# A change to a kernel

A Trainium2 kernel in Tile. Each change is traced through the code before it is run; then its result is given, and at the end why.

## The inputs

The reference program's inputs, by name, type and shape:

~~~text
x: float32 [16, 1024, 32, 32]
L0_conv_w_conv1: float32 [256, 1024]
L0_conv_bn1_s: float32 [256]
L0_conv_bn1_b: float32 [256]
L0_conv_wq: float32 [256, 256]
L0_conv_bnq_s: float32 [256]
L0_conv_bnq_b: float32 [256]
L0_conv_wk: float32 [256, 256]
L0_conv_bnk_s: float32 [256]
L0_conv_bnk_b: float32 [256]
L0_conv_wv: float32 [256, 256]
L0_conv_bnv_s: float32 [256]
L0_conv_bnv_b: float32 [256]
L0_conv_pos_h: float32 [256, 3, 1]
L0_conv_pos_w: float32 [256, 1, 3]
L0_conv_bnatt_s: float32 [256]
L0_conv_bnatt_b: float32 [256]
L0_conv_w_conv3: float32 [1024, 256]
L0_conv_bn3_s: float32 [1024]
L0_conv_bn3_b: float32 [1024]
L1_conv_w1: float32 [256, 1024, 1, 1]
L1_conv_w2: float32 [256, 256, 3, 3]
L1_conv_w3: float32 [1024, 256, 1, 1]
L1_conv_g1: float32 [256]
L1_conv_b1: float32 [256]
L1_conv_m1: float32 [256]
L1_conv_v1: float32 [256]
L1_conv_g2: float32 [256]
L1_conv_b2: float32 [256]
L1_conv_m2: float32 [256]
L1_conv_v2: float32 [256]
L1_conv_g3: float32 [1024]
L1_conv_b3: float32 [1024]
L1_conv_m3: float32 [1024]
L1_conv_v3: float32 [1024]
~~~

## The kernel

This version passes the check below.

~~~python
from contextlib import ExitStack
import concourse.bass as bass
import concourse.tile as tile
from concourse import mybir
from concourse._compat import with_exitstack
from concourse.ap import AP
F32 = mybir.dt.float32
AF = mybir.ActivationFunctionType
ALU = mybir.AluOpType
AX = mybir.AxisListType
P = 128
B, C, H, W = 16, 1024, 32, 32
HW = H * W
WID = 256
NC = C // P
NW = WID // P
HALF = HW // 2
HROWS = H // 2
KK = 9
HEAD_DIM = 8
EPS = 1e-5
RELU = AF.Relu
AHEAD = 4
CHUNKS = 12
EARLY = CHUNKS - 8
NJ = 4
JROWS = H // NJ
JPIX = JROWS * W
PW = W + 2
HALO = (JROWS + 2) * PW
NPOS = 4
G = P // HEAD_DIM
NH = NW * G
NU = 4
NT = H // 2
TILES = NT * NT
_PARAMS = [
    ("L0_conv_bn1_s", NW), ("L0_conv_bn1_b", NW),
    ("L0_conv_bnq_s", NW), ("L0_conv_bnq_b", NW),
    ("L0_conv_bnk_s", NW), ("L0_conv_bnk_b", NW),
    ("L0_conv_bnv_s", NW), ("L0_conv_bnv_b", NW),
    ("L0_conv_bnatt_s", NW), ("L0_conv_bnatt_b", NW),
    ("L0_conv_bn3_s", NC), ("L0_conv_bn3_b", NC),
    ("L1_conv_g1", NW), ("L1_conv_g2", NW), ("L1_conv_g3", NC),
    ("L1_conv_b1", NW), ("L1_conv_b2", NW), ("L1_conv_b3", NC),
    ("L1_conv_m1", NW), ("L1_conv_m2", NW), ("L1_conv_m3", NC),
    ("L1_conv_v1", NW), ("L1_conv_v2", NW), ("L1_conv_v3", NC),
    ("L0_conv_pos_h", 3 * NW), ("L0_conv_pos_w", 3 * NW),
]
_COL = {}
_NPAR = 0
for _n, _k in _PARAMS:
    _COL[_n] = _NPAR
    _NPAR += _k
_NBN = NW + NW + NC
@with_exitstack
def sa_bottleneck_kernel(ctx: ExitStack, tc: tile.TileContext, x, w1t, wqkvt, w3t, u1t, u2t, u3t, params, out):
    nc = tc.nc
    ctx.enter_context(tc.manual_schedule())
    const = ctx.enter_context(tc.tile_pool(name="const", bufs=1))
    wpool = ctx.enter_context(tc.tile_pool(name="wpool", bufs=3))
    xpool = ctx.enter_context(tc.tile_pool(name="xpool", bufs=CHUNKS))
    hpool = ctx.enter_context(tc.tile_pool(name="hpool", bufs=3))
    apool = ctx.enter_context(tc.tile_pool(name="apool", bufs=1))
    ppool = ctx.enter_context(tc.tile_pool(name="ppool", bufs=4))
    zpool = ctx.enter_context(tc.tile_pool(name="zpool", bufs=1))
    psum = ctx.enter_context(tc.tile_pool(name="psum", bufs=4, space=bass.MemoryType.PSUM))
    dram = ctx.enter_context(tc.tile_pool(name="dram", bufs=1, space=bass.MemoryType.DRAM))
    xs, xr = {}, {}
    def load_x(b, c):
        if b < B:
            t = xpool.tile([P, HW], F32, tag="x", name=f"x_{b}_{c}")
            (nc.scalar if b < AHEAD else nc.gpsimd).dma_start(t, x[b, c * P : (c + 1) * P, :])
            xs[b, c] = t
    def load_residual(b, c):
        if b < B:
            t = xpool.tile([P, HW], F32, tag="x", name=f"r_{b}_{c}")
            nc.gpsimd.dma_start(t, x[b, c * P : (c + 1) * P, :])
            xr[b, c] = t
    par = const.tile([P, _NPAR], F32, tag="par", name="par")
    nc.scalar.dma_start(par, params)
    uw = dram.tile([NU, P, NW, NU, WID], F32, tag="uw", name="uw")
    ws = dram.tile([2, P, NW, C], F32, tag="ws", name="ws")
    queue, ready = [], []
    def fetch(name, b):
        t = wpool.tile([P, 2048], F32, tag="w", name=f"{name}_{b}")
        if name[0] == "U":
            i = int(name[1])
            nc.sync.dma_start(t, uw[i].rearrange("p m j o -> p (m j o)"))
            ready.append((name, b, t.rearrange("p (m j o) -> p m j o", m=NW, j=NU)))
            return
        if name in ("w3", "u3"):
            nc.sync.dma_start(t, ws[name == "u3"].rearrange("p n o -> p (n o)"))
            ready.append((name, b, t.rearrange("p (n o) -> p n o", n=NW)))
            return
        src, n = {"w1": (w1t, WID), "wqkv": (wqkvt, 3 * WID), "u1": (u1t, WID)}[name]
        chunks = src.shape[0] // P
        view = t[:, : chunks * n].rearrange("p (c n) -> p c n", n=n)
        src = src.rearrange("(c p) n -> p c n", p=P)
        if b == 0 and name == "w1":
            for c in range(chunks):
                nc.sync.dma_start(view[:, c], src[:, c])
        else:
            nc.sync.dma_start(view, src)
        ready.append((name, b, view))
    def more_weights():
        if queue:
            fetch(*queue.pop(0))
    def take(name, b):
        at, of, t = ready.pop(0)
        assert (at, of) == (name, b), (at, of, name, b)
        return t
    def col(name, j, n=1):
        return par[:, _COL[name] + j : _COL[name] + j + n]
    def bn_block(name):
        return par[:, _COL[name] : _COL[name] + _NBN]
    bn_inv = const.tile([P, _NBN], F32, tag="bn_inv", name="bn_inv")
    bn_sh = const.tile([P, _NBN], F32, tag="bn_sh", name="bn_sh")
    bn_a = const.tile([P, _NBN], F32, tag="bn_a", name="bn_a")
    bn_r = const.tile([P, _NBN], F32, tag="bn_r", name="bn_r")
    bn_t = const.tile([P, _NBN], F32, tag="bn_t", name="bn_t")
    nc.vector.tensor_scalar(bn_a, bn_block("L1_conv_v1"), EPS, None, ALU.add)
    nc.scalar.activation(bn_r, bn_a, AF.Sqrt)
    nc.vector.reciprocal(bn_t, bn_r)
    nc.vector.tensor_mul(bn_t, bn_t, bn_a)
    nc.vector.tensor_add(bn_t, bn_t, bn_r)
    nc.vector.tensor_scalar(bn_t, bn_t, 0.5, None, ALU.mult)
    nc.vector.reciprocal(bn_r, bn_t)
    nc.vector.tensor_mul(bn_inv, bn_r, bn_block("L1_conv_g1"))
    nc.vector.tensor_mul(bn_t, bn_inv, bn_block("L1_conv_m1"))
    nc.vector.tensor_sub(bn_sh, bn_block("L1_conv_b1"), bn_t)
    members = const.tile([P, G], F32, tag="members", name="members")
    nc.gpsimd.memset(members, 1.0)
    for base, sign in ((0, 1), (HEAD_DIM - 1, -1)):
        nc.gpsimd.affine_select(
            out=members,
            in_=members,
            compare_op=ALU.is_ge,
            fill=0.0,
            base=base,
            pattern=[[-sign * HEAD_DIM, G]],
            channel_multiplier=sign,
        )
    offsets = const.tile([P, NW, NPOS], F32, tag="offsets", name="offsets")
    pos = const.tile([P, NW, G, NPOS], F32, tag="pos", name="pos")
    for n in range(NW):
        for half, name in enumerate(("L0_conv_pos_h", "L0_conv_pos_w")):
            nc.vector.tensor_tensor(
                offsets[:, n, 2 * half : 2 * half + 2],
                col(name, 3 * n, 2),
                col(name, 3 * n + 2).to_broadcast([P, 2]),
                ALU.subtract,
            )
        nc.vector.tensor_tensor(
            pos[:, n],
            members.unsqueeze(2).to_broadcast([P, G, NPOS]),
            offsets[:, n].unsqueeze(1).to_broadcast([P, G, NPOS]),
            ALU.mult,
        )
    ones = const.tile([P, P], F32, tag="ones", name="ones")
    nc.gpsimd.memset(ones, 1.0)
    eye = const.tile([P, P], F32, tag="eye", name="eye")
    nc.gpsimd.affine_select(
        out=eye, in_=ones, compare_op=ALU.is_equal, fill=0.0, base=0, pattern=[[-1, P]], channel_multiplier=1
    )
    def temporary(name):
        return ppool.tile([P, 2 * HW], F32, tag="t", name=name)
    def scaled_weights():
        scales = (col("L0_conv_bn3_s", 0, NC), bn_inv[:, 2 * NW : 2 * NW + NC])
        diags, scaled = [], []
        for scale in scales:
            diag = temporary("diag")[:, :C]
            nc.vector.tensor_tensor(
                diag.rearrange("p (o m) -> p o m", m=P),
                eye.unsqueeze(1).to_broadcast([P, NC, P]),
                scale.unsqueeze(2).to_broadcast([P, NC, P]),
                ALU.mult,
            )
            diags.append(diag)
        for src in (w3t, u3t):
            t = temporary("scaled").rearrange("p (n o) -> p n o", n=NW)
            nc.sync.dma_start(t, src.rearrange("(n p) o -> p n o", p=P))
            scaled.append(t)
        yield
        for which in range(2):
            row = psum.tile([P, C], F32, tag="ps", name="row")
            for half in range(2):
                nc.tensor.matmul(
                    row[:, halves(half)], ones, diags[which][:, halves(half)], start=True, stop=True
                )
            for n in range(NW):
                t = scaled[which][:, n, :]
                nc.vector.tensor_tensor(t, t, row, ALU.mult)
            nc.sync.dma_start(ws[which], scaled[which])
    def winograd_weights():
        n = 3 * WID
        for m in range(NW):
            first, second, third, fourth = (temporary("g") for _ in range(4))
            g = first[:, :n], first[:, n : 2 * n], second[:, :n]
            mid = second[:, n : 2 * n], third[:, :n]
            s, t = third[:, n : 2 * n], fourth[:, :n]
            def spread(g, dst, n):
                nc.vector.tensor_add(s[:, :n], g[0], g[2])
                nc.vector.tensor_scalar(t[:, :n], g[1], 0.5, None, ALU.mult)
                for to, op in zip(dst, (ALU.add, ALU.subtract)):
                    nc.vector.scalar_tensor_tensor(to, s[:, :n], 0.5, t[:, :n], ALU.mult, op)
            for i in range(3):
                nc.sync.dma_start(g[i], u2t[m * P : (m + 1) * P, i * n : (i + 1) * n])
            spread(g, mid, n)
            for i, row in enumerate((g[0], mid[0], mid[1], g[2])):
                u = xpool.tile([P, HW], F32, tag="x", name="u").rearrange("p (j o) -> p j o", j=NU)
                row = row.rearrange("p (j o) -> p j o", j=3)
                spread([row[:, j, :] for j in range(3)], (u[:, 1, :], u[:, 2, :]), WID)
                nc.vector.tensor_copy(u[:, 0, :], row[:, 0, :])
                nc.vector.tensor_copy(u[:, 3, :], row[:, 2, :])
                nc.sync.dma_start(uw[i][:, m], u)
    pads = []
    for name in ("kp", "vh"):
        t = const.tile([P, NW, H + 2, PW], F32, tag=name, name=name)
        nc.gpsimd.memset(t, 0.0)
        pads.append(t)
    kp, vh = pads
    def inside(t, n):
        return t[:, n, 1 : 1 + H, 1 : 1 + W]
    def rows(ap):
        return ap.rearrange("p (r w) -> p r w", w=W)
    def halves(half):
        return slice(half * HALF, (half + 1) * HALF)
    def reduce_conv(chunk, wt, evict, done=True):
        ps = [psum.tile([P, HW], F32, tag="ps", name="ps") for _ in range(NW)]
        for c in range(NC):
            src = chunk(c)
            for n in range(NW):
                for half in range(2):
                    nc.tensor.matmul(
                        ps[n][:, halves(half)],
                        wt[:, c, n * P : (n + 1) * P],
                        src[:, halves(half)],
                        start=(c == 0),
                        stop=(c == NC - 1),
                    )
            if c == NC - 1:
                for n in range(NW):
                    evict(n, ps[n])
                if done:
                    more_weights()
            yield c
    class Expand:
        def __init__(self, b, shift):
            self.b, self.shift, self.ahead = b, shift, []
        def seed(self):
            ps = psum.tile([P, HW], F32, tag="ps", name="ps")
            nc.scalar.activation(ps, xr[self.b, len(self.ahead)], AF.Identity)
            self.ahead.append(ps)
        def chunks(self, wt, src, then):
            for o in range(NC):
                ps = self.ahead[o]
                for half in range(2):
                    for n in range(NW):
                        nc.tensor.matmul(
                            ps[:, halves(half)],
                            wt[:, n, o * P : (o + 1) * P],
                            src[:, n, halves(half)],
                            start=False,
                            stop=(n == NW - 1),
                            skip_group_check=True,
                        )
                (self.seed if o + 2 < NC else then)()
                nc.scalar.activation(xr[self.b, o], ps, RELU, bias=self.shift(o), scale=1.0)
                if o == NC - 1:
                    more_weights()
                yield o
    def nothing():
        pass
    def first_conv(b, w1, done=True):
        h = hpool.tile([P, NW, HW], F32, tag="h", name=f"h_{b}")
        def evict(n, ps):
            nc.scalar.activation(
                h[:, n, :], ps, RELU, bias=col("L0_conv_bn1_b", n), scale=col("L0_conv_bn1_s", n)
            )
        hidden[b] = h
        yield from reduce_conv(lambda c: xs.pop((b, c)), w1, evict, done)
    hidden, projected, attended = {}, {}, {}
    def by_quarter(name, width, per):
        t = dram.tile([NJ, NW, P * per // HEAD_DIM, width], F32, tag=name, name=name)
        return t.rearrange("j n c w -> n c j w"), t.rearrange("j n (g d) w -> (j n g) (d w)", d=per)
    def project(b, wqkv, done=True):
        h = hidden.pop(b)
        def conv(which, n):
            ps = psum.tile([P, HW], F32, tag="ps", name="ps")
            at = which * WID + n * P
            for half in range(2):
                for m in range(NW):
                    nc.tensor.matmul(
                        ps[:, halves(half)],
                        wqkv[:, m, at : at + P],
                        h[:, m, halves(half)],
                        start=(m == 0),
                        stop=(m == NW - 1),
                    )
            return ps
        def norm(dst, src, name, n, func):
            nc.scalar.activation(
                dst, src, func,
                bias=col(f"L0_conv_{name}_b", n), scale=col(f"L0_conv_{name}_s", n),
            )
        def halo(name, which, func, pad):
            t = apool.tile([P, HEAD_DIM, HALO], F32, tag=name, name=f"{name}_{b}")
            moved[name] = t.rearrange("p d (r w) -> p d r w", w=PW)
            room, back = by_quarter(name, HALO, HEAD_DIM)
            for n in range(NW):
                norm(inside(pad, n), rows(conv(which, n)), name, n, func)
                block = pad[:, n]
                nc.sync.dma_start(
                    room[n], AP(block.tensor, block.offset, [block.ap[0], [JROWS * PW, NJ], [1, HALO]])
                )
                if n == NW - 1:
                    nc.gpsimd.dma_start(t.rearrange("p d w -> p (d w)"), back)
                yield name, n
        moved = projected[b] = {}
        yield from halo("bnk", 1, RELU, kp)
        q = ppool.tile([P, NW, HW], F32, tag="t", name=f"q_{b}")
        moved["q"] = apool.tile([P, HEAD_DIM, JPIX], F32, tag="qc", name=f"qc_{b}")
        room, back = by_quarter("q", JPIX, HEAD_DIM)
        for n in range(NW):
            norm(q[:, n, :], conv(0, n), "bnq", n, RELU)
            nc.sync.dma_start(room[n], q[:, n, :].rearrange("p (j w) -> p j w", j=NJ))
            if n == NW - 1:
                nc.gpsimd.dma_start(moved["q"].rearrange("p d w -> p (d w)"), back)
            yield "q", n
        for at in halo("bnv", 2, AF.Identity, vh):
            if at[1] == 0:
                ps = psum.tile([P, HW], F32, tag="ps", name="ps")
                for half in range(2):
                    for n in range(NW):
                        nc.tensor.matmul(
                            ps[n * G * NPOS : (n + 1) * G * NPOS, halves(half)],
                            pos[:, n].rearrange("p g t -> p (g t)"),
                            q[:, n, halves(half)],
                            start=True,
                            stop=True,
                        )
                by_offset = ppool.tile([P, 2 * HW], F32, tag="t", name="by_offset")[:, :HW]
                nc.scalar.activation(by_offset, ps, AF.Identity)
                pc = apool.tile([P, NPOS, JPIX], F32, tag="pc", name=f"pc_{b}")
                room, back = by_quarter("pos", JPIX, NPOS)
                by_offset = by_offset.rearrange("p (j w) -> p j w", j=NJ)
                for n in range(NW):
                    nc.sync.dma_start(room[n], by_offset[n * G * NPOS : (n + 1) * G * NPOS])
                nc.gpsimd.dma_start(pc.rearrange("p t w -> p (t w)"), back)
                moved["pos"] = pc
            elif done:
                more_weights()
            yield at
    def by_row(t):
        return t.rearrange("p d (r w) -> p d r w", w=W)
    def logits(b):
        qc, kc, pc = (projected[b][name] for name in ("q", "bnk", "pos"))
        e = apool.tile([P, KK, JPIX], F32, tag="e", name=f"e_{b}")
        for k in range(KK):
            i, j = divmod(k, 3)
            t = ppool.tile([P, HEAD_DIM, JPIX], F32, tag="t", name="prod")
            nc.vector.tensor_tensor(
                by_row(t), by_row(qc), kc[:, :, i : i + JROWS, j : j + W], ALU.mult
            )
            yield 2.3
            nc.vector.tensor_add(t[:, 0:4], t[:, 0:4], t[:, 4:8])
            nc.vector.tensor_add(t[:, 0:2], t[:, 0:2], t[:, 2:4])
            nc.vector.tensor_add(e[:, k, :], t[:, 0], t[:, 1])
            yield 2.4
        by_tap = e.rearrange("p (i j) n -> p i j n", i=3)
        shape = [P, 2, 3, JPIX]
        part = by_tap[:, 0:2]
        nc.vector.tensor_tensor(part, part, pc[:, 0:2].unsqueeze(2).to_broadcast(shape), ALU.add)
        shape = [P, 3, 2, JPIX]
        part = by_tap[:, :, 0:2]
        nc.vector.tensor_tensor(part, part, pc[:, 2:4].unsqueeze(1).to_broadcast(shape), ALU.add)
        yield 3.5
        def tree(op, dst):
            t = ppool.tile([P, 2 * HW], F32, tag="t", name="tree")[:, :HW]
            t = t.rearrange("p (k n) -> p k n", k=4)
            nc.vector.tensor_tensor(t, e[:, 0:4, :], e[:, 4:8, :], op)
            nc.vector.tensor_tensor(t[:, 0:2, :], t[:, 0:2, :], t[:, 2:4, :], op)
            nc.vector.tensor_tensor(dst, t[:, 0, :], t[:, 1, :], op)
            nc.vector.tensor_tensor(dst, dst, e[:, 8, :], op)
        mx = apool.tile([P, JPIX], F32, tag="mx", name="mx")
        tree(ALU.max, mx)
        yield 2.7
        nc.vector.tensor_tensor(e, e, mx.unsqueeze(1).to_broadcast([P, KK, JPIX]), ALU.subtract)
        yield 2.6
        yield None
        nc.scalar.activation(e, e, AF.Exp)
        yield 3.0
        se = apool.tile([P, JPIX], F32, tag="mx", name="se")
        tree(ALU.add, se)
        nc.vector.reciprocal(se, se)
        yield 3.9
        weights_of[b] = e, se
    weights_of = {}
    def weighted(b):
        e, se = weights_of.pop(b)
        vc = projected.pop(b)["bnv"]
        acc = ppool.tile([P, HEAD_DIM, JPIX], F32, tag="t", name="acc")
        def term(k, dst):
            i, j = divmod(k, 3)
            nc.vector.tensor_tensor(
                by_row(dst),
                rows(e[:, k, :]).unsqueeze(1).to_broadcast([P, HEAD_DIM, JROWS, W]),
                vc[:, :, i : i + JROWS, j : j + W],
                ALU.mult,
            )
        term(0, acc)
        yield 2.3
        for k in range(1, KK):
            t = ppool.tile([P, HEAD_DIM, JPIX], F32, tag="t", name="term")
            term(k, t)
            yield 2.3
            nc.vector.tensor_add(acc, acc, t)
            yield 2.3
        nc.vector.tensor_mul(acc, acc, se.unsqueeze(1).to_broadcast([P, HEAD_DIM, JPIX]))
        a = hpool.tile([P, NW, HW], F32, tag="h", name=f"a_{b}")
        room, back = by_quarter("a", JPIX, HEAD_DIM)
        nc.sync.dma_start(back, acc.rearrange("p d w -> p (d w)"))
        for n in range(NW):
            nc.gpsimd.dma_start(a[:, n, :].rearrange("p (j w) -> p j w", j=NJ), room[n])
        attended[b] = a
        side.ready[b] = side.vector + 2.3 + RELAY
        yield 2.3
    def finish_attended(b):
        if b in relu_done:
            return
        relu_done.add(b)
        for n in range(NW):
            nc.scalar.activation(
                attended[b][:, n, :], attended[b][:, n, :], RELU,
                bias=col("L0_conv_bnatt_b", n), scale=col("L0_conv_bnatt_s", n),
            )
    relu_done = set()
    def attend(b):
        yield from logits(b)
        yield from weighted(b)
    def last_conv(b):
        return Expand(b, lambda o: col("L0_conv_bn3_b", o))
    def reduce_one(b):
        def evict(n, ps):
            nc.scalar.activation(
                inside(vh, n), rows(ps), RELU, bias=bn_sh[:, n : n + 1], scale=bn_inv[:, n : n + 1]
            )
        yield from reduce_conv(lambda c: xr[b, c], take("u1", b), evict)
    def transform(b):
        SIGNS = ((0, 2, ALU.subtract), (1, 2, ALU.add), (2, 1, ALU.subtract), (1, 3, ALU.subtract))
        for i0, i1, op in SIGNS:
            t = zpool.tile([P, NW, NT, PW], F32, tag="tv", name="tv")
            nc.vector.tensor_tensor(
                t, vh[:, :, i0 : i0 + 2 * NT - 1 : 2, :], vh[:, :, i1 : i1 + 2 * NT - 1 : 2, :], op
            )
            v = ppool.tile([P, NU, NW, TILES], F32, tag="t", name="v")
            for j, (j0, j1, opj) in enumerate(SIGNS):
                nc.vector.tensor_tensor(
                    v[:, j].rearrange("p n (r w) -> p n r w", w=NT),
                    t[:, :, :, j0 : j0 + 2 * NT - 1 : 2],
                    t[:, :, :, j1 : j1 + 2 * NT - 1 : 2],
                    opj,
                )
            yield v
    def winograd_conv(b, forms, early):
        h2 = hpool.tile([P, NW, HW], F32, tag="h", name=f"h2_{b}")
        hidden_one[b] = h2
        image = h2.rearrange("p n (r two w) -> p two (n r) w", two=2, w=W)
        even, odd = ([image[:, parity, :, at::2] for at in range(2)] for parity in range(2))
        us, sums, firsts, diffs = {}, {}, {}, {}
        def small(name):
            return zpool.tile([P, NW * TILES], F32, tag=name, name=name, bufs=2)
        def by_tile(ap):
            return ap.rearrange("p (r w) -> p r w", w=NT)
        def products(i, j, at, start):
            if i not in us:
                us[i] = take(f"U{i}", b), early.pop(0)
                sums[i] = psum.tile([P, 2, NW * TILES], F32, tag="ps", name="ps")
            u, v = us[i]
            for n in range(NW):
                for m in range(NW):
                    nc.tensor.matmul(
                        sums[i][:, at, n * TILES : (n + 1) * TILES],
                        u[:, m, j, n * P : (n + 1) * P],
                        v[:, j, m, :],
                        start=(start and m == 0 and n == 0),
                        stop=(m == NW - 1),
                        skip_group_check=True,
                    )
        def first(i):
            products(i, 1, 0, True)
            firsts[i] = small("m1")
            nc.scalar.activation(firsts[i], sums[i][:, 0], AF.Identity)
        def third(i):
            products(i, 3, 1, True)
        def second(i):
            products(i, 2, 0, False)
            both = small("m12")
            nc.scalar.activation(both, sums[i][:, 0], AF.Identity)
            diffs[i] = small("d")
            nc.vector.scalar_tensor_tensor(diffs[i], firsts[i], 2.0, both, ALU.mult, ALU.subtract)
            return 0.7
        def last(i):
            products(i, 0, 0, False)
            more_weights()
            one, three = (by_tile(sums[i][:, at]) for at in range(2))
            two = by_tile(diffs[i])
            if i < 2:
                to = (even, odd)[i]
                nc.vector.tensor_tensor(to[1], two, three, ALU.subtract)
                nc.scalar.activation(to[0], one, AF.Identity)
                if i == 1:
                    for at in range(2):
                        nc.vector.tensor_tensor(even[at], even[at], odd[at], ALU.add)
            else:
                nc.vector.tensor_tensor(two, two, three, ALU.subtract)
                for at, z in enumerate((one, two)):
                    if i == 2:
                        nc.vector.tensor_tensor(even[at], even[at], z, ALU.add)
                    nc.vector.tensor_tensor(odd[at], odd[at], z, ALU.subtract)
            if i == 0:
                early.append(next(forms))
            return (4.7, 2.0, 3.5, 2.1)[i]
        early.append(next(forms))
        for part, i in (
            (third, 0), (first, 0), (third, 1), (second, 0), (first, 1), (last, 0), (second, 1),
            (third, 2), (first, 2), (last, 1), (third, 3), (first, 3), (second, 2), (second, 3),
            (last, 2), (last, 3),
        ):
            yield part, part(i) or 0.0
    hidden_one = {}
    def finish_winograd(b):
        h2 = hidden_one[b]
        for n in range(NW):
            nc.scalar.activation(
                h2[:, n, :], h2[:, n, :], RELU,
                bias=bn_sh[:, NW + n : NW + n + 1], scale=bn_inv[:, NW + n : NW + n + 1],
            )
    def expand_last(b):
        return Expand(b, lambda o: bn_sh[:, 2 * NW + o : 2 * NW + o + 1])
    class Side:
        def __init__(self):
            self.tensor = self.vector = 0.0
            self.jobs, self.ready = [], {}
        def add(self, b):
            self.jobs.append((b, attend(b), self.tensor + RELAY))
        def step(self):
            b, parts, at = self.jobs[0]
            self.vector = max(self.vector, at)
            if self.waits:
                self.tensor = max(self.tensor, self.vector + 0.5)
                self.vector = self.tensor
                self.waits = False
            cost = next(parts, "end")
            if cost == "end":
                self.jobs.pop(0)
            elif cost is None:
                self.waits = True
            else:
                self.vector += cost
        waits = False
        def run(self):
            while self.jobs and max(self.vector + 0.5 * self.waits, self.jobs[0][2]) < self.tensor:
                self.step()
        def passes(self, us, leave=True):
            self.tensor += us
            if leave:
                self.run()
        def other(self, us):
            self.vector = max(self.vector, self.tensor) + us
        def finish(self, b):
            while any(job[0] == b for job in self.jobs):
                self.step()
        def until(self, us):
            self.tensor = max(self.tensor, us)
            self.run()
    CHUNK, GROUP, RELAY = 3.43, 1.72, 13.0
    side = Side()
    def along(main):
        for _ in main:
            side.passes(CHUNK)
    def cycle(b, conv3):
        side.until(side.ready[b])
        along(conv3.chunks(take("w3", b), attended.pop(b), nothing))
        along(reduce_one(b))
        forms = transform(b)
        early = []
        def form():
            early.append(next(forms))
            side.other(4.0)
        more = b + 2 < B
        if AHEAD <= b + 2 < B:
            for c in first_conv(b + 2, take("w1", b + 2)):
                if c + EARLY < NC:
                    load_x(b + 2, c + EARLY)
                if c in (0, 3):
                    form()
                side.passes(CHUNK)
        else:
            form()
            side.until(side.vector)
            form()
        for c in range(EARLY):
            load_residual(b + 1, c)
        last = expand_last(b)
        for at, (_, cost) in enumerate(winograd_conv(b, forms, early)):
            side.other(cost)
            if not more and at in (12, 14):
                last.seed()
            side.passes(GROUP, leave=b < 2)
        if more:
            for at in project(b + 2, take("wqkv", b + 2)):
                if at == ("bnk", 0):
                    finish_winograd(b)
                elif at[0] == "bnv":
                    last.seed()
                side.passes(CHUNK)
            side.passes(2.0)
            side.add(b + 2)
        else:
            finish_winograd(b)
        following = last_conv(b + 1) if b + 1 < B else None
        for o in last.chunks(
            take("u3", b), hidden_one.pop(b), following.seed if following else nothing
        ):
            nc.scalar.dma_start(out[b, o * P : (o + 1) * P, :], xr.pop((b, o)))
            if 0 < o:
                load_next(b, o - 1)
            if o == NC - 1:
                load_next(b, o)
            side.passes(CHUNK)
            if following and b + 1 in attended and (
                o == NC - 1 or side.ready[b + 1] + 8 < side.tensor
            ):
                finish_attended(b + 1)
        if following:
            side.finish(b + 1)
            finish_attended(b + 1)
        return following
    def load_next(b, o):
        if o + EARLY < NC:
            load_residual(b + 1, o + EARLY)
        elif b + 3 >= AHEAD:
            load_x(b + 3, o + EARLY - NC)
    queue += [("w1", 0), ("wqkv", 0)]
    for b in range(B):
        queue += [("w3", b), ("u1", b)]
        if AHEAD <= b + 2 < B:
            queue.append(("w1", b + 2))
        queue += [(f"U{i}", b) for i in range(NU)]
        if b + 2 < B:
            queue.append(("wqkv", b + 2))
        queue.append(("u3", b))
    def start_conv(b, done=False):
        for c in first_conv(b, w1, done):
            if b + 1 < AHEAD:
                load_x(b + 1, c)
            elif c + EARLY < NC:
                load_residual(0, c + EARLY)
            yield c
    for c in range(NC):
        load_x(0, c)
    more_weights()
    more_weights()
    w1, wqkv = take("w1", 0), take("wqkv", 0)
    scaling = scaled_weights()
    next(scaling)
    for c in start_conv(0):
        if c == 1:
            next(scaling, None)
            winograd_weights()
            more_weights()
        side.passes(CHUNK)
    for _ in project(0, wqkv, False):
        side.passes(CHUNK)
    for c in range(EARLY):
        load_residual(0, c)
    side.add(0)
    along(start_conv(1))
    along(start_conv(2))
    for _ in project(1, wqkv):
        side.passes(CHUNK)
    side.add(1)
    along(start_conv(3, True))
    side.finish(0)
    conv3 = last_conv(0)
    for _ in range(2):
        conv3.seed()
    finish_attended(0)
    for b in range(B):
        conv3 = cycle(b, conv3)
def kernel(**inputs):
    import numpy as _np
    import concourse.bacc as _bacc
    import concourse.tile as _tile
    from concourse import mybir as _mybir
    from concourse.bass_utils import run_bass_kernel_spmd as _run
    a = {name: _np.asarray(v) for name, v in inputs.items()}
    def columns(v):
        v = v.reshape(-1, P, v.size // v.shape[0])
        return v.transpose(1, 0, 2).reshape(P, -1)
    layout = {
        "x": a["x"].reshape(B, C, HW),
        "w1t": a["L0_conv_w_conv1"].T,
        "wqkvt": _np.concatenate([a[f"L0_conv_w{n}"].T for n in "qkv"], axis=1),
        "w3t": a["L0_conv_w_conv3"].T,
        "u1t": a["L1_conv_w1"].reshape(WID, C).T,
        "u2t": a["L1_conv_w2"].transpose(1, 2, 3, 0).reshape(WID, KK * WID),
        "u3t": a["L1_conv_w3"].reshape(C, WID).T,
        "params": _np.concatenate([columns(a[name]) for name, _ in _PARAMS], axis=1),
    }
    nc = _bacc.Bacc("TRN2", target_bir_lowering=False, num_devices=1)
    arrays, args = {}, []
    for name, v in layout.items():
        v = _np.ascontiguousarray(v)
        arrays[f"in_{name}_dram"] = v
        args.append(
            nc.dram_tensor(f"in_{name}_dram", v.shape, _mybir.dt.from_np(v.dtype), kind="ExternalInput").ap()
        )
    args.append(nc.dram_tensor("out_0_dram", (B, C, HW), _mybir.dt.float32, kind="ExternalOutput").ap())
    with _tile.TileContext(nc) as tc:
        sa_bottleneck_kernel(tc, *args)
    r = _run(nc, [arrays], core_ids=[0])
    return r.results[0]["out_0_dram"].reshape(B, C, H, W)
~~~

## The check

Each version is built for the chip and then run in the instruction-level simulator with its race detector on. The run must end, and the outputs must be finite and agree with the reference within bounds. A version can fail by a data race, a semaphore race, a deadlock, NaN or inf, wrong values, a read of memory that it has not written, or a refusal by the build. The simulator fills memory that was never written with NaN and refuses most reads of bytes that still belong to an earlier tile. Tile gives a tile its slot at its first write; tiles of one tag take their slots in the order in which the code first writes them, while other ready work may be reordered; a deadlock over slots is found when the kernel is built. The race detector takes semaphore waits and drains, with what follows from them, as order. Queue order serves between TensorE's matmuls and transposes, except in the row-tile case below; on another engine it does not order a compute instruction's write after an earlier compute instruction's read, whatever the distance. It also counts as data races, when nothing orders them, two engines on one PSUM bank and 32-partition quadrant, reads included; two matmuls from different row tiles of one tiling mode into one bank and quadrant; and two Pool instructions in which different Q7 cores both read or both write the same 16 partitions, the cores being counted from each operand's start partition. A wait on an engine's compute instruction covers its earlier compute instructions. Most reads of SBUF or PSUM bytes last written under another tensor's name are refused, padding included.

## Change 1, to the kernel above

~~~diff
--- before.py
+++ after.py
@@ -93,7 +93,8 @@
             nc.sync.dma_start(t, ws[name == "u3"].rearrange("p n o -> p (n o)"))
             ready.append((name, b, t.rearrange("p (n o) -> p n o", n=NW)))
             return
-        src, n = {"w1": (w1t, WID), "wqkv": (wqkvt, 3 * WID), "u1": (u1t, WID)}[name]
+        src = {"w1": w1t, "wqk": wqkvt[:, : 2 * WID], "wv": wqkvt[:, 2 * WID :], "u1": u1t}[name]
+        n = src.shape[1]
         chunks = src.shape[0] // P
         view = t[:, : chunks * n].rearrange("p (c n) -> p c n", n=n)
         src = src.rearrange("(c p) n -> p c n", p=P)
@@ -194,6 +195,10 @@
             nc.sync.dma_start(ws[which], scaled[which])
     def winograd_weights():
         n = 3 * WID
+        sizes = {"bnk": HEAD_DIM * HALO, "qc": HEAD_DIM * JPIX, "bnv": HEAD_DIM * HALO, "e": KK * JPIX}
+        rooms = [apool.tile([P, size], F32, tag=tag, name="u") for tag, size in sizes.items()]
+        def room_for(m, i):
+            return rooms[2 * m + i // 2][:, i % 2 * HW :][:, :HW]
         for m in range(NW):
             first, second, third, fourth = (temporary("g") for _ in range(4))
             g = first[:, :n], first[:, n : 2 * n], second[:, :n]
@@ -208,7 +213,7 @@
                 nc.sync.dma_start(g[i], u2t[m * P : (m + 1) * P, i * n : (i + 1) * n])
             spread(g, mid, n)
             for i, row in enumerate((g[0], mid[0], mid[1], g[2])):
-                u = xpool.tile([P, HW], F32, tag="x", name="u").rearrange("p (j o) -> p j o", j=NU)
+                u = room_for(m, i).rearrange("p (j o) -> p j o", j=NU)
                 row = row.rearrange("p (j o) -> p j o", j=3)
                 spread([row[:, j, :] for j in range(3)], (u[:, 1, :], u[:, 2, :]), WID)
                 nc.vector.tensor_copy(u[:, 0, :], row[:, 0, :])
@@ -247,31 +252,34 @@
             yield c
     class Expand:
         def __init__(self, b, shift):
-            self.b, self.shift, self.ahead = b, shift, []
-        def seed(self):
+            self.b, self.shift, self.ahead = b, shift, {}
+        def seed(self, o):
             ps = psum.tile([P, HW], F32, tag="ps", name="ps")
-            nc.scalar.activation(ps, xr[self.b, len(self.ahead)], AF.Identity)
-            self.ahead.append(ps)
-        def chunks(self, wt, src, then):
-            for o in range(NC):
-                ps = self.ahead[o]
+            nc.scalar.activation(ps, xr[self.b, o], AF.Identity)
+            self.ahead[o] = ps
+        def begin(self, wt, src):
+            self.wt, self.src = wt, src
+        def chunks(self, of, then=()):
+            following = [(self, o) for o in of[2:]] + list(then)
+            for at, o in enumerate(of):
+                ps = self.ahead.pop(o)
                 for half in range(2):
                     for n in range(NW):
                         nc.tensor.matmul(
                             ps[:, halves(half)],
-                            wt[:, n, o * P : (o + 1) * P],
-                            src[:, n, halves(half)],
+                            self.wt[:, n, o * P : (o + 1) * P],
+                            self.src[:, n, halves(half)],
                             start=False,
                             stop=(n == NW - 1),
                             skip_group_check=True,
                         )
-                (self.seed if o + 2 < NC else then)()
+                if at < len(following):
+                    into, which = following[at]
+                    into.seed(which)
                 nc.scalar.activation(xr[self.b, o], ps, RELU, bias=self.shift(o), scale=1.0)
                 if o == NC - 1:
                     more_weights()
                 yield o
-    def nothing():
-        pass
     def first_conv(b, w1, done=True):
         h = hpool.tile([P, NW, HW], F32, tag="h", name=f"h_{b}")
         def evict(n, ps):
@@ -284,16 +292,17 @@
     def by_quarter(name, width, per):
         t = dram.tile([NJ, NW, P * per // HEAD_DIM, width], F32, tag=name, name=name)
         return t.rearrange("j n c w -> n c j w"), t.rearrange("j n (g d) w -> (j n g) (d w)", d=per)
-    def project(b, wqkv, done=True):
+    def project(b, wqk, wv, done=True):
         h = hidden.pop(b)
         def conv(which, n):
             ps = psum.tile([P, HW], F32, tag="ps", name="ps")
-            at = which * WID + n * P
+            wt, at = (wqk, which * WID) if which < 2 else (wv, 0)
+            wt, at = wt(), at + n * P
             for half in range(2):
                 for m in range(NW):
                     nc.tensor.matmul(
                         ps[:, halves(half)],
-                        wqkv[:, m, at : at + P],
+                        wt[:, m, at : at + P],
                         h[:, m, halves(half)],
                         start=(m == 0),
                         stop=(m == NW - 1),
@@ -318,7 +327,6 @@
                     nc.gpsimd.dma_start(t.rearrange("p d w -> p (d w)"), back)
                 yield name, n
         moved = projected[b] = {}
-        yield from halo("bnk", 1, RELU, kp)
         q = ppool.tile([P, NW, HW], F32, tag="t", name=f"q_{b}")
         moved["q"] = apool.tile([P, HEAD_DIM, JPIX], F32, tag="qc", name=f"qc_{b}")
         room, back = by_quarter("q", JPIX, HEAD_DIM)
@@ -328,7 +336,8 @@
             if n == NW - 1:
                 nc.gpsimd.dma_start(moved["q"].rearrange("p d w -> p (d w)"), back)
             yield "q", n
-        for at in halo("bnv", 2, AF.Identity, vh):
+        ps = None
+        for at in halo("bnk", 1, RELU, kp):
             if at[1] == 0:
                 ps = psum.tile([P, HW], F32, tag="ps", name="ps")
                 for half in range(2):
@@ -340,7 +349,8 @@
                             start=True,
                             stop=True,
                         )
-                by_offset = ppool.tile([P, 2 * HW], F32, tag="t", name="by_offset")[:, :HW]
+            else:
+                by_offset = q[:, 0, :]
                 nc.scalar.activation(by_offset, ps, AF.Identity)
                 pc = apool.tile([P, NPOS, JPIX], F32, tag="pc", name=f"pc_{b}")
                 room, back = by_quarter("pos", JPIX, NPOS)
@@ -349,7 +359,11 @@
                     nc.sync.dma_start(room[n], by_offset[n * G * NPOS : (n + 1) * G * NPOS])
                 nc.gpsimd.dma_start(pc.rearrange("p t w -> p (t w)"), back)
                 moved["pos"] = pc
-            elif done:
+                if done:
+                    more_weights()
+            yield at
+        for at in halo("bnv", 2, AF.Identity, vh):
+            if done and at[1] == NW - 1:
                 more_weights()
             yield at
     def by_row(t):
@@ -580,77 +594,103 @@
     def along(main):
         for _ in main:
             side.passes(CHUNK)
-    def cycle(b, conv3):
+    def cycle(b, conv3, held):
         side.until(side.ready[b])
-        along(conv3.chunks(take("w3", b), attended.pop(b), nothing))
-        along(reduce_one(b))
+        conv3.begin(take("w3", b), attended.pop(b))
+        along(conv3.chunks(range(NC)))
+        if AHEAD <= b + 2 < B:
+            for c in first_conv(b + 2, take("w1", b + 2)):
+                if c + EARLY < NC:
+                    load_x(b + 2, c + EARLY)
+                side.passes(CHUNK)
+        last = expand_last(b)
+        for c in reduce_one(b):
+            if held and c in (5, 6):
+                held.seed(c - 1)
+            side.passes(CHUNK)
         forms = transform(b)
         early = []
         def form():
             early.append(next(forms))
             side.other(4.0)
-        more = b + 2 < B
-        if AHEAD <= b + 2 < B:
-            for c in first_conv(b + 2, take("w1", b + 2)):
-                if c + EARLY < NC:
-                    load_x(b + 2, c + EARLY)
-                if c in (0, 3):
-                    form()
-                side.passes(CHUNK)
-        else:
-            form()
-            side.until(side.vector)
+        parts = None
+        if b + 2 < B:
+            wqk, wv = once(lambda: take("wqk", b + 2)), once(lambda: take("wv", b + 2))
+            parts = project(b + 2, wqk, wv)
+        form()
+        for at in range(4 if parts else 0):
+            next(parts)
+            if at == 3:
+                form()
+            side.passes(CHUNK + 2.0 * (at == 2))
+        if not parts:
+            if held:
+                expand(held, (4, 5))
             form()
         for c in range(EARLY):
             load_residual(b + 1, c)
-        last = expand_last(b)
         for at, (_, cost) in enumerate(winograd_conv(b, forms, early)):
             side.other(cost)
-            if not more and at in (12, 14):
-                last.seed()
+            if not parts and at in (12, 14):
+                at = at // 2 - 6
+                held.seed(6 + at) if held else last.seed(at)
             side.passes(GROUP, leave=b < 2)
-        if more:
-            for at in project(b + 2, take("wqkv", b + 2)):
-                if at == ("bnk", 0):
+        if parts:
+            for at in range(2):
+                next(parts)
+                if at == 0:
                     finish_winograd(b)
-                elif at[0] == "bnv":
-                    last.seed()
+                last.seed(at)
                 side.passes(CHUNK)
-            side.passes(2.0)
             side.add(b + 2)
         else:
             finish_winograd(b)
+            if held:
+                expand(held, (6, 7), [(last, 0), (last, 1)])
         following = last_conv(b + 1) if b + 1 < B else None
-        for o in last.chunks(
-            take("u3", b), hidden_one.pop(b), following.seed if following else nothing
-        ):
+        last.begin(take("u3", b), hidden_one.pop(b))
+        leave = B - 3 < b + 1 < B
+        expand(last, range(4 if leave else NC), [(following, 0), (following, 1)] if following else [])
+        if following:
+            side.finish(b + 1)
+            finish_attended(b + 1)
+        return following, last if leave else None
+    def once(get):
+        got = []
+        def value():
+            if not got:
+                got.append(get())
+            return got[0]
+        return value
+    def expand(last, of, then=()):
+        b = last.b
+        for o in last.chunks(of, then):
             nc.scalar.dma_start(out[b, o * P : (o + 1) * P, :], xr.pop((b, o)))
-            if 0 < o:
+            if o != of[0]:
                 load_next(b, o - 1)
-            if o == NC - 1:
+            if o == of[-1]:
                 load_next(b, o)
             side.passes(CHUNK)
-            if following and b + 1 in attended and (
+            if b + 1 in attended and b + 1 < B and (
                 o == NC - 1 or side.ready[b + 1] + 8 < side.tensor
             ):
                 finish_attended(b + 1)
-        if following:
-            side.finish(b + 1)
-            finish_attended(b + 1)
-        return following
     def load_next(b, o):
         if o + EARLY < NC:
             load_residual(b + 1, o + EARLY)
         elif b + 3 >= AHEAD:
             load_x(b + 3, o + EARLY - NC)
-    queue += [("w1", 0), ("wqkv", 0)]
+    queue += [("w1", 0), ("wqk", 0), ("wv", 0)]
     for b in range(B):
-        queue += [("w3", b), ("u1", b)]
+        queue.append(("w3", b))
         if AHEAD <= b + 2 < B:
             queue.append(("w1", b + 2))
+        queue.append(("u1", b))
+        if b + 2 < B:
+            queue.append(("wqk", b + 2))
         queue += [(f"U{i}", b) for i in range(NU)]
         if b + 2 < B:
-            queue.append(("wqkv", b + 2))
+            queue.append(("wv", b + 2))
         queue.append(("u3", b))
     def start_conv(b, done=False):
         for c in first_conv(b, w1, done):
@@ -663,7 +703,7 @@
         load_x(0, c)
     more_weights()
     more_weights()
-    w1, wqkv = take("w1", 0), take("wqkv", 0)
+    w1, wqk = take("w1", 0), take("wqk", 0)
     scaling = scaled_weights()
     next(scaling)
     for c in start_conv(0):
@@ -671,25 +711,26 @@
             next(scaling, None)
             winograd_weights()
             more_weights()
+            wv = take("wv", 0)
         side.passes(CHUNK)
-    for _ in project(0, wqkv, False):
+    for _ in project(0, lambda: wqk, lambda: wv, False):
         side.passes(CHUNK)
     for c in range(EARLY):
         load_residual(0, c)
     side.add(0)
     along(start_conv(1))
     along(start_conv(2))
-    for _ in project(1, wqkv):
+    for _ in project(1, lambda: wqk, lambda: wv):
         side.passes(CHUNK)
     side.add(1)
     along(start_conv(3, True))
     side.finish(0)
-    conv3 = last_conv(0)
-    for _ in range(2):
-        conv3.seed()
+    conv3, held = last_conv(0), None
+    for o in range(2):
+        conv3.seed(o)
     finish_attended(0)
     for b in range(B):
-        conv3 = cycle(b, conv3)
+        conv3, held = cycle(b, conv3, held)
 def kernel(**inputs):
     import numpy as _np
     import concourse.bacc as _bacc
~~~

### Trace

1. The hunks in order:
   - `fetch`: `wqkv` splits into `wqk` (2×512 columns) and `wv` (2×256).
   - `winograd_weights`: `u` moves from xpool tag "x" to apool tags bnk, qc, bnv, e.
   - `Expand`: `ahead` becomes a dict, with `begin`, `of` and `then`.
   - `project`: the order becomes q, bnk, bnv, and `by_offset` reuses `q[:, 0, :]`.
   - `cycle`: `first_conv` comes before `reduce_one`, four parts of `project` come before the Winograd part, and `held` defers chunks 4..7 in the last cycles.
   - The weight queue and the start-up code are reordered.

2. Rooms for `u`. Widths are 2720, 2048, 2720 and 2304 floats. `rooms[2 * m + i // 2]` reaches 0..3, and `i % 2 * HW` ends at 2048, so every view fits. The tags keep their maximum sizes. The later `bnk_0`, `qc_0` and `bnv_0` are fully written by their `back` DMAs, and `e` by nine `e[:, k, :]` adds, before any read. No byte is read under the old name.

3. Weight order, start. `w1`, `wqk`, `wv` fill three slots. In `project(1)`, bnk n=1 fetches w3_0 after the last `wqk` use and bnv n=1 fetches u1_0. `start_conv(3, True)` fetches wqk_2. Cycle 0 takes w3, u1, wqk while fetching U0 (conv3 end), U1 (reduce end) and U2 (bnk n=1). `last(0..3)` fetches U3, wv, u3, w3_1; bnv n=1 fetches u1_1 and the u3 end wqk_3. Each fetch follows the last use of the tile it replaces, and the `take` order matches.

4. Middle trip, b=2: ready are w3, w1, u1. conv3 fetches wqk, `first_conv` U0, reduce U1, bnk n=1 U2. The lazy `once` takes wqk before U0 and wv after U3. This matches the queue.

5. Last trips. `leave` is true for b=13 and 14. Cycle 14 starts with u3_13 still live, plus w3_14 and u1_14. conv3 and reduce fetch U0, U1; `last(0)` fetches U2 before `third(2)`; `last(1)` U3 before `third(3)`; then u3_14 and w3_15. `expand(held, (6, 7), ...)` reaches o=7 and fetches u1_15. Three slots suffice, and the assert holds. Cycle 15 repeats it with the queue running dry.

6. xpool, 12 slots. At the start of cycle b≥2, r_b holds 8 and x_{b+2} holds 4; `load_x(b + 2, c + EARLY)` follows consumption of x c. That fits with the new order. In cycle 14, r_14 (8) and r_13 4..7 (4) fill it. `expand(held, (4, 5))` frees two, then four r_15 loads are issued, so r_15_2 and r_15_3 wait for r_13 6 and 7. Is that a cycle? Those are released by PE, ACT and scalar-queue DMAs, none of which needs anything behind the waiting gpsimd DMA; `a_15` is first needed by `finish_attended(15)`, issued after both held chunks. No cycle.

7. hpool, 3 slots, cycle 0: h_2, h_3 and h2_0 are live, and a_1 needs h_2 released. By the `Side` clock: T=174.49 at the start, weighted(1) has 3 of 17 steps done at T=229.37, 7 done before Winograd, 13 after it (T=272.61), and 15 when bnv n=1 has been issued (T=279.47). The step that writes a_1 is the 18th, after h_2's last read. Cycle 1 needs only h_3, h2_1 and a_2 once a_1 is spent. In cycle 14 the set is h2_13, h2_14, a_15 once a_14 is spent. It fits.

8. apool, bufs=1. qc, bnk and pc of `b + 2` are written about when reduce ends. logits(1) has finished with qc and kc well before T=229.37, being past its exp at T=215.65. bnv_2 is written with two `term` reads of bnv_1 still to be issued; that DMA waits for Vector, while Vector needs nothing from gpsimd for those terms. It is only a delay.

9. ppool, 4 slots, cycle 0: acc, term, v0, q coexist. v1 comes after q's last access. v2 needs q gone, which asks for ACT and two sync DMAs, neither waiting on Vector. With acc, v0, v1, v2 live, the next term waits for v0's release by `products(0, 0)`. PE gets there from ACT evictions `firsts` and `both`, without the `diffs` that Vector issues later. It closes.

10. PSUM, 4 slots of two banks. Reduce in cycle 14 uses two, and `held.seed(4)` and `(5)` two more; both seeds are consumed before Winograd, whose late seeds sit at the old positions 12 and 14. The pos tile spans one bnk conv: at most a few tiles. Seeds use `start=False`, and ScalarE leaves the has_written bits alone, as the Trainium skill's PSUM page says, so bits must be set already. Every previous user (convs, pos over 64+64 partitions, both halves of `sums`) writes all 512 columns of each bank, so the bits are set and the seed is added to.

11. `by_offset = q[:, 0, :]`: the ACT write follows the pos matmuls and the `room[0]` DMA that read it, and Tile's access history orders them. Its 128 partitions are covered by n=0 and n=1 of pos.

12. vh is shared by reduce_one and bnv. The fourth form reads vh at `last(0)`; bnv writes only after the Winograd loop. kp belongs only to bnk. `reduce_one` reads `xr[b, c]` before `last` overwrites or pops them.

13. `chunks` with `range(4)`: seeds go to 2, 3, then following 0, 1. With (4, 5) there are none, and with (6, 7) they go to last 0, 1. Each `ahead.pop(o)` has its seed. `load_next` covers each o once. Column offsets: k at 256 of `wqk`, v at 0 of `wv`.

14. Weighing: no fault was found. The riskiest access is the cycle 14 wait of r_15_2 on tiles released later, closed by held chunks 6 and 7 using only PE, ACT and scalar DMAs. Next is a_1's slot, closed by step 18 coming after bnv n=1. The forecast is that the version passes.

Verdict before the run: it passes the check (chance of passing: 86 in 100).

### Result

The version passed the check.

## Why change 1 passed

A near version deadlocked:

~~~text
DeadlockException: Deadlock detected!
Tile wv_2_1006 (needed by I-1007, InstDMACopy from kernel.py::105) is waiting for a slot of tag 'w' of pool 'wpool' (bufs=3); all of that tag's slots are held by U1_0_857, U2_0_911, U3_0_970.
Tile v_927 (needed by I-928, InstTensorTensor from kernel.py::470) is waiting for a slot of tag 't' of pool 'ppool' (bufs=4); all of that tag's slots are held by acc_847, q_2_891, term_914, v_886.
If the tiles on a line above must be live at the same time, raise bufs= for their tag or give some of them another tag.
  line 760, in kernel: with _tile.TileContext(nc) as tc:
~~~

From that version to this one:

~~~diff
--- before.py
+++ after.py
@@ -328,5 +328,4 @@
                 yield name, n
         moved = projected[b] = {}
-        yield from halo("bnk", 1, RELU, kp)
         q = ppool.tile([P, NW, HW], F32, tag="t", name=f"q_{b}")
         moved["q"] = apool.tile([P, HEAD_DIM, JPIX], F32, tag="qc", name=f"qc_{b}")
@@ -337,8 +336,7 @@
             if n == NW - 1:
                 nc.gpsimd.dma_start(moved["q"].rearrange("p d w -> p (d w)"), back)
-                if done:
-                    more_weights()
             yield "q", n
-        for at in halo("bnv", 2, AF.Identity, vh):
+        ps = None
+        for at in halo("bnk", 1, RELU, kp):
             if at[1] == 0:
                 ps = psum.tile([P, HW], F32, tag="ps", name="ps")
@@ -352,5 +350,6 @@
                             stop=True,
                         )
-                by_offset = ppool.tile([P, 2 * HW], F32, tag="t", name="by_offset")[:, :HW]
+            else:
+                by_offset = q[:, 0, :]
                 nc.scalar.activation(by_offset, ps, AF.Identity)
                 pc = apool.tile([P, NPOS, JPIX], F32, tag="pc", name=f"pc_{b}")
@@ -361,5 +360,9 @@
                 nc.gpsimd.dma_start(pc.rearrange("p t w -> p (t w)"), back)
                 moved["pos"] = pc
-            elif done:
+                if done:
+                    more_weights()
+            yield at
+        for at in halo("bnv", 2, AF.Identity, vh):
+            if done and at[1] == NW - 1:
                 more_weights()
             yield at
@@ -618,7 +621,7 @@
         for at in range(4 if parts else 0):
             next(parts)
-            if at == 1:
+            if at == 3:
                 form()
-            side.passes(CHUNK)
+            side.passes(CHUNK + 2.0 * (at == 2))
         if not parts:
             if held:
@@ -639,5 +642,5 @@
                     finish_winograd(b)
                 last.seed(at)
-                side.passes(CHUNK + 2.0 * (at == 0))
+                side.passes(CHUNK)
             side.add(b + 2)
         else:
~~~

The tight place is ppool tag "t", four slots, in cycle 0, where attention of image 1 overlaps `project` of image 2 and the Winograd forms. The code keeps it right: q and bnk come first, `for at in halo("bnk", 1, RELU, kp)` contains the pos matmuls, `by_offset = q[:, 0, :]` takes no new slot, and `if at == 3: form()` makes the second form after q's last access. q's slot can then drain before the third form needs one.

The near version read q for pos only in bnv n=0, after Winograd. Its message lists `acc_847, q_2_891, term_914, v_886` as holders while `v_927` waits. Likely `v_886` is form 1 and `v_927` form 2. Form 1 is freed by `last(1)`, but on TensorE `third(2)`, which needs form 2, stands before it. The Vector add that frees `term_914` likely stands behind `v_927`'s write; acc lives longer still. The `wv_2_1006` line follows: it waits for U1, also freed by `last(1)`.

Now the fourth form can meet acc, a term, v1 and v2, but `last(1)` frees v1 and comes before `third(3)`. The deciding rules are two: slots at first write in code order, which is the checker's, and the written order on each engine, which this kernel's `tc.manual_schedule()` fixes; the holders come from the message.

On a chip. No chip run of this version is shown, and a pass in the simulator leaves that open.

The trace in hindsight. The forecast was right, and step 9 decided it: "v1 comes after q's last access", with v0 freed by TensorE without Vector's `diffs`. Step 9 stops before the fourth form, made in `last(0)`, where ten weighted steps are done and a term is live; v1, freed by `last(1)`, covers it. Step 8 is false in "two `term` reads of bnv_1 still to be issued": 14 of 17 steps are done when that DMA is issued, so only the k=8 read remains. Step 7's clock recounts correctly (174.49, 229.37, 272.61, 279.47; 3, 7, 13, 15 steps). Step 14 ranks r_15_2 as riskiest; the near run shows q in ppool was. The pass settles the slot doubts for the build.

To carry over. When part of a stage is hoisted before a loop that allocates from the same tag, check that every hoisted tile has its last reader before the loop's next first write, or that some slot is freed by work not queued behind that write.
